# A change to a kernel

A Trainium2 kernel in raw Bass. Each change is traced through the code before it is run; then its result is given, and at the end why.

## The inputs

The reference program's inputs, by name, type and shape:

~~~text
x: float32 [3125, 256]
src: int32 [50000]
dst: int32 [50000]
edge_attr_16: float32 [50000, 16]
edge_type_3: int32 [50000]
node_type_6: int32 [3125]
L0_gnn_Wk: float32 [6, 256, 256]
L0_gnn_bk: float32 [6, 256]
L0_gnn_Wq: float32 [6, 256, 256]
L0_gnn_bq: float32 [6, 256]
L0_gnn_Wv: float32 [6, 256, 256]
L0_gnn_bv: float32 [6, 256]
L0_gnn_relation_pri: float32 [3, 8]
L0_gnn_Wa: float32 [3, 32, 32]
L0_gnn_Wm: float32 [3, 32, 32]
L0_gnn_ln_g: float32 [256]
L0_gnn_ln_b: float32 [256]
L0_mix_Wqkv: float32 [768, 256]
L0_mix_ln1_g: float32 [256]
L0_mix_ln1_b: float32 [256]
L0_mix_W1: float32 [256, 256]
L0_mix_b1: float32 [256]
L0_mix_W2: float32 [256, 256]
L0_mix_b2: float32 [256]
L0_mix_ln2_g: float32 [256]
L0_mix_ln2_b: float32 [256]
L0_ffn_attention_mask: float32 [8, 1, 1, 128]
L0_ffn_wr: float32 [256, 1]
L0_ffn_br: float32 [1]
L0_ffn_w1: float32 [256, 1024]
L0_ffn_b1: float32 [1024]
L0_ffn_w2: float32 [1024, 256]
L0_ffn_b2: float32 [256]
~~~

## The kernel

This version passes the check below. Parts that the changes do not touch are left out, as marked.

~~~python
from contextlib import ExitStack
import numpy as np
import concourse.bass as bass
import concourse.mybir as mybir
F32 = mybir.dt.float32
I32 = mybir.dt.int32
BF16 = mybir.dt.bfloat16
ALU = mybir.AluOpType
ACT = mybir.ActivationFunctionType
AX = mybir.AxisListType.X
RMAX = bass.bass_isa.ReduceOp.max
ds = bass.ds
P = 128
N, D = 3125, 256
C = D // P
H, DK = 8, 32
NTY, ETY = 6, 3
TH = ETY * H
NT = -(-N // P)
NP = NT * P
LAST = N - (NT - 1) * P
NS = (N + NTY * (P - 1)) // P
# ... lines 23 to 32 left out
KW = WN * ETY
# ... lines 34 to 51 left out
BITS, ROUNDS = 4, 8
# ... lines 53 to 55 left out
def build(nc, a, out):
    def scratch(name, shape, dt=F32):
        return nc.dram_tensor(name, shape, dt, kind="Internal").ap()
    kv_d = scratch("kv_scratch", (NP + NS * P, 2 * D))
    q_d = scratch("q_scratch", (NP + NS * P, ETY * D))
# ... lines 61 to 64 left out
    perm_d = scratch("perm_scratch", (NS * P, 1), I32)
    v_d = scratch("edge_v_scratch", (NB, P, BT * D))
    x_d = a["x"]
    q_rows = q_d.rearrange("n (t d) -> (n t) d", d=D)
    with ExitStack() as ctx:
# ... lines 70 to 88 left out
        ident = sb("ident", [P, P])
        identb = sb("identb", [P, P], BF16)
        ones = sb("ones", [P, P])
        wqT = sb("wqT", [P, C, D])
        w1T = sb("w1T", [P, C, D])
        w2T = sb("w2T", [P, C, D])
        vec_names = ["L0_gnn_ln_g", "L0_gnn_ln_b", "L0_mix_ln2_g", "L0_mix_ln2_b", "L0_mix_b2", "L0_ffn_b2"]
        vecs = {n: sb("v_" + n, [P, D]) for n in vec_names}
# ... lines 97 to 103 left out
        bd_m = sb("bd_m", [P, ETY, P])
        iota_n = sb("iota_n", [P, 1])
        nhalf = sb("nhalf", [P, NT])
        kvd = sb("kvd", [P, C, 132])
# ... lines 108 to 111 left out
        mask3 = sb("mask3", [P, ET, ETY], BF16)
# ... lines 113 to 128 left out
        bd_a = big.take(C, ETY, P)
# ... lines 130 to 145 left out
        slot_i = big.take(NS).bitcast(I32)
        slot_j = big.take(NS)
# ... lines 148 to 163 left out
        slot_ty = big.take(NS)
        slot_tyi = big.take(NS).bitcast(I32)
        from_i = big.take(NS).bitcast(I32)
        to_i = big.take(NS).bitcast(I32)
# ... lines 168 to 176 left out
        xgT = edge.take(2, D)
        wq = edge.take(2, C * D)
        qT = edge.take(2, C * P)
        mix_end = big.at
        big.reset(mix_at)
        qmin = big.take(2, D)
        qexp = big.take(2, D)
        qf = big.take(2, D)
        tx = big.take(2, D)
        xh = big.take(2, D)
        x1T = big.take(3, D)
        hT = big.take(2, D)
        assert big.at <= rel_end
        big.reset(xs_at)
        x2m = big.take(2, D)
# ... lines 192 to 196 left out
        tab_kv = edge.take(2, 2 * D)
        tab_q = edge.take(2, ETY * D)
# ... lines 199 to 235 left out
        selT = edge.take(C, ETY, P)
# ... lines 237 to 251 left out
        stg = [big.take(C, ETY, UN * RW) for _ in range(2)]
        keep = big.take(2, UN // CG, D)
        fsp = big.take(C, ETY, NG)
# ... lines 255 to 260 left out
        heads, tails, total = wqT, w1T, w2T
# ... lines 262 to 280 left out
        psum = ctx.enter_context(nc.psum_tensor("ps", [P, 8 * 512], F32))
        ps = [psum[:, i * 512:(i + 1) * 512] for i in range(8)]
# ... lines 283 to 298 left out
        class Tile:
            def __init__(self, i, k, n):
                self.i, self.k, self.n, self.t = i, k, n, 2 * i + k
            def at(self, d):
                j = self.k + d
                v = Tile(self.i + j // 2, j % 2, self.n)
                return None if isinstance(v.t, int) and not 0 <= v.t < self.n else v
        def over(eng, n, body, first=1, more=0, ahead=1):
            for t in range(2 * first):
                body(Tile(t // 2, t % 2, n))
            end = (n - ahead) // 2
            with eng.Fori(first, end) as i:
                body(Tile(i, 0, n))
                body(Tile(i, 1, n))
            for t in range(2 * end, n + more):
                body(Tile(t // 2, t % 2, n))
        def flat(n, body, more=0):
            for t in range(n + more):
                body(Tile(t // 2, t % 2, n))
        def seen(eng, event, tile, unit=1):
            if tile is not None:
                eng.wait_ge(event[tile.k], unit * (tile.i + 1))
        def seen_all(eng, event, n, unit=1):
            seen(eng, event, Tile((n - 1) // 2, (n - 1) % 2, n), unit)
            seen(eng, event, Tile((n - 2) // 2, (n - 2) % 2, n), unit)
# ... lines 324 to 343 left out
        def window_marks(c, dve, dist_t, in_t):
            c(dve.scalar_tensor_tensor(in_t, dist_t, 0.0, valid[:, :], ALU.is_ge, ALU.mult))
            c(dve.scalar_tensor_tensor(in_t, dist_t, float(WN), in_t, ALU.is_lt, ALU.mult))
            c(dve.scalar_tensor_tensor(dist_t, dist_t, float(ETY), typf[:, :], ALU.mult, ALU.add))
            c(dve.scalar_tensor_tensor(dist_t, dist_t, 1.0, in_t, ALU.add, ALU.mult))
            c(dve.tensor_scalar(keyb[:, :], dist_t, -1.0, None, ALU.add))
        def type_marks(c, dve, in_t, tmp):
            for t in range(ETY):
# ... lines 352 to 371 left out
        g_in, g_T, g_Tc, g_w, g_kv, g_kvc, g_q, g_qc, g_qp, g_qpc, g_kvout, g_qout = (
            pair(n) for n in ("g_rows", "g_T", "g_Tc", "g_weights", "g_kv", "g_kvc", "g_q", "g_qc", "g_qp", "g_qpc",
                              "g_kv_stored", "g_q_stored"))
        m_q, m_min, m_exp, m_kf, m_t, m_tx, m_r1, m_rs, m_xh, m_T, m_x1, m_h, m_g, m_y, m_c, m_r2, m_out, m_st = (
            pair(n) for n in ("mix_q", "mix_min", "mix_exp", "mix_kf", "mix_t", "mix_tx", "mix_rstd_1", "mix_shift", "mix_xh",
                              "mix_turned", "mix_x1", "mix_h", "mix_gelu", "mix_y", "mix_stats_2", "mix_rstd_2", "mix_out",
# ... lines 378 to 380 left out
        with nc.Block() as block:
            @block.sync
            def _(sp):
# ... lines 384 to 405 left out
                sp.dma_start(perm_d.rearrange("(j p) o -> j (p o)", p=P), perm_i[0:NS, :]).then_inc(s_pinit, 16)
                qkv = a["mix_WqkvT"].rearrange("(c p) o -> p c o", p=P)
                sp.dma_start(wkvT, qkv[:, :, D:3 * D]).then_inc(s_vec, 16)
                sp.dma_start(wqT[:, :, :], qkv[:, :, 0:D]).then_inc(s_vec, 16)
# ... lines 410 to 427 left out
                for n in vec_names:
                    spread(vecs[n][:, :], a[n].rearrange("(r d) -> r d", r=1), D)
# ... lines 430 to 435 left out
                sp.dma_start(w1T[:, :, :], a["mix_W1T"].rearrange("(c p) o -> p c o", p=P)).then_inc(s_vec, 16)
# ... lines 437 to 443 left out
                for t in range(ETY):
                    sp.dma_start(q_d[N:NP, t * D:(t + 1) * D], rows[LAST:P, NT - 1, :]).then_inc(s_xnst, 16)
# ... lines 446 to 452 left out
                sp.dma_start(perm_i[0:NS, :], perm_d.rearrange("(j p) o -> j (p o)", p=P)).then_inc(s_pback, 16)
# ... lines 454 to 457 left out
                flat(NT, keep_mix)
                seen_all(sp, m_st, NT, 16)
                sp.wait_ge(s_colst, 16 * 5)
                sp.wait_ge(s_xnst, 16 * (5 + ETY))
            @block.gpsimd
            def _(pool):
                c = Chain(pool, pc)
                pool.memset(raw[:, 0:2, ERAW - 1, :], 0)
                pool.memset(raw[:, 2, ERAW - 1, :], ETY)
# ... lines 467 to 470 left out
                c(pool.memset(ident[:, :], 0.0))
                c(pool.affine_select(out=ident[:, :], in_=ident[:, :], compare_op=ALU.not_equal, fill=1.0, base=0,
# ... lines 473 to 477 left out
                c(pool.iota(slot_i, pattern=[[1, NS]], base=0, channel_multiplier=0))
                c(pool.iota(node_i, pattern=[[P, NT]], base=0, channel_multiplier=1))
                pool.tensor_copy(slot_j, slot_i)
                pool.tensor_copy(identb[:, :], ident[:, :])
# ... lines 482 to 496 left out
                for t in range(NT):
                    n = P if t < NT - 1 else LAST
                    pool.indirect_dma_start(perm_d[:, :], bass.IndirectOffsetOnAxis(ap=pos_i[0:n, t:t + 1], axis=0),
# ... lines 500 to 506 left out
                pool.wait_ge(s_perm, 1)
                pool.wait_ge(s_xnst, 16 * (5 + ETY))
                def load(t):
                    if t is None:
                        return
                    seen(pool, g_T, t.at(-2))
# ... lines 513 to 534 stand in the diff
                        return
                    seen(pool, ready, t)
# ... lines 537 to 546 stand in the diff
                    if t is None:
                        return
                    seen(act, T_ps, t.at(-2))
                    seen(act, xn_done, t)
                    settle(act)
                    act.activation(xs[:, ds(t.k, 1), :], rows[:, ds(t.t, 1), :], ACT.Copy).then_inc(xs_done[t.k], 1)
                def front(t):
                    if t is None:
# ... lines 555 to 558 left out
                    act.activation(cols[:, :, ds(t.t * P, P)], chunks(ps[t.k][:, 0:D]), ACT.Copy).then_inc(cols_done[t.k], 1)
                def body(t):
                    front(t.at(1))
                    fixed(t.at(2))
                    seen(act, acc_done, t.at(-2))
                    seen(act, k_ps, t)
                    act.activation(vf[t.k][:, :, 0:P], chunks(ps[4 + t.k][:, 0:D]), ACT.Copy).then_inc(v_done[t.k], 1)
                    seen(act, kf_done, t.at(-2))
                    seen(act, min_done, t)
                    act.activation(kexp[:, t.k, :], kmin[:, t.k, :], ACT.Exp).then_inc(exp_done[t.k], 1)
                act.wait_ge(s_zero, 1)
                fixed(Tile(0, 0, NT))
                fixed(Tile(0, 1, NT))
                front(Tile(0, 0, NT))
                over(act, NT, body, ahead=2)
                def turn_in(t):
                    if t is None:
                        return
                    seen(act, g_q, t.at(-2))
                    seen(act, g_T, t)
                    act.activation(xgT[:, t.k, :], ps[0][:, 0:D], ACT.Copy).then_inc(g_Tc[t.k], 1)
                def weights(t):
                    if t is None:
                        return
                    ty = act.value_load(slot_tyi[0:1, t.t:t.t + 1], min_val=0, max_val=NTY - 1)
                    seen(act, g_q, t.at(-2))
                    settle(act)
                    act.activation(wq[:, t.k, :].rearrange("p (c o) -> p c o", c=C),
                                   wall[:, ds(ty, 1), :, 2 * D:3 * D].rearrange("p a c o -> p (a c) o"), ACT.Copy
                                   ).then_inc(g_w[t.k], 1)
                def q_out(t):
                    if t is None:
                        return
                    seen(act, g_qout, t.at(-2), 16)
# ... lines 593 to 612 stand in the diff
                    seen(act, m_rs, t)
                    seen(act, m_T, t.at(-2))
                    act.activation(xh[:, t.k, :], tx[:, t.k, :], ACT.Identity, bias=nmr[:, t.k:t.k + 1],
                                   scale=rss[:, t.k, 0:1]).then_inc(m_xh[t.k], 1)
                def elu(t):
                    if t is None:
# ... lines 619 to 625 stand in the diff
                def affine(t):
                    if t is None:
                        return
# ... lines 629 to 635 stand in the diff
                    if t is None:
                        return
# ... lines 638 to 652 stand in the diff
                pe.wait_ge(s_tyf, 1)
                pe.transpose(ps[7][:, 0:NT], typ_t[0:NT, :], ident[0:NT, 0:NT]).then_inc(s_tyT, 1)
                pe.wait_ge(s_isty, 1)
                marked = is_ty.rearrange("p y t -> p (y t)")
                pe.matmul(ps[7][:, 0:NTY * NT], tri, marked, start=True, stop=True)
                pe.matmul(ps[7][:, 256:256 + NTY * NT], ones[:, :], marked, start=True, stop=True).then_inc(s_tysum, 1)
                pe.wait_ge(s_rawf, 1)
                for j in range(3):
                    for b in range(ERAW):
                        r = min(P, ET - b * P)
                        ins = pe.transpose(ps[j][:, b * P:b * P + r], rawf[0:r, j, b * P:(b + 1) * P], ident[0:r, 0:r])
# ... lines 664 to 671 left out
                def front(t):
                    if t is None:
# ... lines 674 to 676 left out
                    for ch in range(C):
                        ins = pe.transpose(ps[t.k][:, ch * P:(ch + 1) * P], xs[:, t.k, ch * P:(ch + 1) * P], ident[:, :])
                    ins.then_inc(T_ps[t.k], 1)
                def back(t, n=P):
                    if t is None:
# ... lines 682 to 688 left out
                def body(t):
                    front(t.at(1))
                    back(t.at(-2))
                    seen(pe, xT_done, t)
                    seen(pe, kf_done, t.at(-2))
                    seen(pe, v_done, t.at(-2))
                    for j in range(2):
                        for ch in range(C):
                            ins = pe.matmul(ps[2 + 2 * j + t.k][:, 0:D], xT_s[:, t.k, ch * P:(ch + 1) * P],
                                            wkvT[:, ch, j * D:(1 + j) * D], start=(ch == 0), stop=(ch == C - 1))
                    ins.then_inc(k_ps[t.k], 1)
                front(Tile(0, 0, NT))
                over(pe, NT, body)
                back(Tile((NT - 2) // 2, 1, NT))
                back(Tile((NT - 1) // 2, 0, NT), LAST)
                pe.matmul(ps[6][:, 0:2 * 129], zero[:, 0:P], zero[:, 0:2 * 129], start=False, stop=True).then_inc(s_closed, 1)
                pe.wait_ge(s_permf, 1)
                pe.transpose(ps[7][:, 0:NS], perm_f[0:NS, :], ident[0:NS, 0:NS]).then_inc(s_permT, 1)
                pe.wait_ge(s_perm, 1)
                pe.wait_ge(s_kvd, 1)
                pe.wait_ge(s_w, 48)
                pe.wait_ge(s_pri, 1)
# ... lines 711 to 717 stand in the diff
                    ins.then_inc(g_T[t.k], 1)
# ... lines 719 to 771 stand in the diff
                    if t is None:
                        return
                    seen(pe, m_x1, t)
# ... lines 775 to 781 stand in the diff
                    if t is None:
# ... lines 783 to 811 stand in the diff
                dve.memset(bd_a, 0.0)
                dve.memset(bd_m[:, :, :], 0.0).then_inc(s_bdz, 1)
                dve.wait_ge(s_types, 32)
                dve.wait_ge(s_const, 1)
                dve.tensor_copy(typ_t[0:NT, :], typ_i[0:NT, :]).then_inc(s_tyf, 1)
# ... lines 817 to 871 left out
                dve.tensor_scalar(base_q[:, :], base0, float(ETY), None, ALU.mult)
# ... lines 873 to 890 left out
                def front(t):
                    if t is None:
                        return
                    row = rows[:, ds(t.t, 1), :]
                    dve.tensor_scalar(row, row, mv_all[:, ds(t.t, 1), 0:1].rearrange("p a b -> p (a b)"),
                                      rstd_all[:, ds(t.t, 1)], ALU.subtract, ALU.mult).then_inc(xn_done[t.k], 1)
                def back(t):
                    if t is None:
# ... lines 899 to 903 left out
                def body(t):
                    front(t.at(2))
                    back(t.at(-1))
                    seen(dve, k_ps, t)
                    seen(dve, exp_done, t.at(-2))
                    dve.tensor_scalar(kmin[:, t.k, :], ps[2 + t.k][:, 0:D], 0.0, None, ALU.min).then_inc(min_done[t.k], 1)
                front(Tile(0, 0, NT))
                front(Tile(0, 1, NT))
                over(dve, NT, body, ahead=2)
                back(Tile((NT - 1) // 2, 0, NT))
# ... lines 914 to 916 left out
                dve.tensor_copy(perm_f[0:NS, :], perm_i[0:NS, :]).then_inc(s_permf, 1)
                dve.wait_ge(s_closed, 1)
                for ch in range(C):
                    c(dve.tensor_tensor(kvd[:, ch, 0:P], ps[6][:, ch * 129:ch * 129 + P], hmask[:, 0:P], ALU.mult))
                    c(dve.tensor_copy(zero[:, ch:ch + 1], ps[6][:, ch * 129 + P:ch * 129 + P + 1]))
                    c(dve.tensor_scalar(kvd[:, ch, P:P + 4], hmask[:, P:P + 4], zero[:, ch:ch + 1], None, ALU.mult))
                dve.wait_ge(s_permT, 1)
                c(dve.tensor_copy(to_i, ps[7][:, 0:NS]))
                c(dve.tensor_scalar(from_i, ps[7][:, 0:NS], float(N - 1), None, ALU.min))
                dve.wait_ge(s_vec, 16 * N_VEC)
                dve.wait_ge(s_bd, 16 * (P // DK) * (C + 1))
                c(dve.tensor_tensor(vecs["L0_mix_ln2_b"][:, :], vecs["L0_mix_ln2_b"][:, :], vecs["L0_gnn_ln_b"][:, :], ALU.add))
                c(dve.tensor_scalar(pri[:, :], pri[:, :], float(1.0 / np.sqrt(DK).astype(np.float32)), None, ALU.mult))
                for ch in range(C):
                    m = bd_a[:, ch, :, :].rearrange("p t (h d) -> p t h d", d=DK)
                    ins = dve.tensor_tensor(m, m, pri[:, :].rearrange("p (t h d) -> p t h d", t=ETY, d=1)
                                            [:, :, 4 * ch:4 * ch + 4, :].to_broadcast([P, ETY, 4, DK]), ALU.mult)
                ins.then_inc(s_pri, 1)
                seen_all(dve, xT_done, NT)
# ... lines 936 to 956 stand in the diff
                        return
                    seen(dve, m_r1, t)
                    seen(dve, m_xh, t.at(-2))
# ... lines 960 to 973 stand in the diff
                                         ALU.add))
                    cm(dve.reciprocal(den[:, t.k, :], den[:, t.k, :]))
                    cm(dve.tensor_tensor(tx[:, t.k, :].rearrange("p (c h d) -> p c h d", c=C, d=DK),
                                         t3d[:, :, 0:P].rearrange("p c (h d) -> p c h d", d=DK),
                                         den[:, t.k, :].rearrange("p (c h d) -> p c h d", c=C, d=1).to_broadcast([P, C, 4, DK]),
                                         ALU.mult))
                    cm(dve.tensor_tensor(tx[:, t.k, :], tx[:, t.k, :], rows[:, t.t, :], ALU.add))
                    cm(dve.bn_stats(sts[:, t.k, :], tx[:, t.k, :]))
                    dve.bn_aggr(mvs[:, t.k, :], sts[:, t.k, :]).then_inc(m_tx[t.k], 1)
                def residual(t):
                    if t is None:
# ... lines 985 to 991 stand in the diff
                    if t is None:
                        return
                    seen(dve, m_c, t)
                    cm(dve.scalar_tensor_tensor(x2m[:, t.k, :], x2m[:, t.k, :], mvs[:, 2 + t.k, 0:1], vecs["L0_mix_ln2_g"][:, :],
                                                ALU.subtract, ALU.mult))
                    seen(dve, m_r2, t)
# ... lines 998 to 1011 stand in the diff
        bc, ab, oh, oT, oc, qd, pr, sc, ms, yd, ye, ud, ue = (sem(n) for n in (
            "keys_spread", "distances", "onehotT", "onehot_ps", "onehot", "q_rows", "products", "scores", "messages",
            "rows_summed", "rows_kept", "sums_ps", "sums_kept"))
        mk, mxd, mT, mr, mB, sbt, exd, zz, ws = (sem(n) for n in (
            "marked", "maxima", "maxima_turned", "maxima_known", "maxima_spread", "subtracted", "exponentials",
            "totals", "weights"))
# ... lines 1018 to 1035 left out
        with nc.Block() as block:
            @block.sync
            def _(sp):
                def q_window(g):
                    s, u = g % QRING, g // QRING
                    at_least(sp, qd, g - QRING + 1)
                    for hg in range(2):
                        at = sp.value_load(base_q[0:1, 2 * g + hg:2 * g + hg + 1], min_val=0, max_val=ETY * (NP - KW // ETY - 1))
                        sp.dma_start(qwin[64 * hg:64 * hg + 64, s, :], q_rows[ds(at, 64), :]).then_inc(qin[s], 16)
# ... lines 1045 to 1049 left out
                with sp.If(n > 1):
                    sp.wait_ge(fb_d, 16 * (NB + 1))
                    sp.wait_ge(fb_p, 1)
                    with sp.Fori(0, NPASS) as r:
                        for hg in range(2):
                            with sp.Fori(0, NB) as b:
                                sp.wait_ge(fb_k, (2 * r + hg) * NB + b + 1)
                                settle(sp)
                                sp.dma_start(fb_v.rearrange("p k d -> p (k d)"),
                                             v_d[ds(b, 1), :, :].rearrange("b p d -> p (b d)")).then_inc(fb_h, 16)
            @block.gpsimd
            def _(pool):
                def rows_of(g):
                    s = g % RING
                    at_least(pool, yd, g - RING + 1)
                    for k in range(EG):
                        e = EG * g + k
                        pool.indirect_dma_start(kv[:, s, k, :], None, kv_d[0:N, :],
                                                bass.IndirectOffsetOnAxis(ap=src_i[:, e:e + 1], axis=0)).then_inc(got[s], 16)
# ... lines 1069 to 1072 left out
                for ch in range(C):
                    v = selT[:, ch, :, :].rearrange("p t (g d) -> p t g d", d=DK)
                    c(pool.affine_select(out=v, in_=v, compare_op=ALU.not_equal, fill=1.0, base=-4 * ch,
                                         pattern=[[-H, ETY], [-1, 4], [0, DK]], channel_multiplier=1))
# ... lines 1077 to 1081 left out
                with pool.If(n > 1):
# ... lines 1083 to 1086 left out
                    with pool.Fori(0, NB) as b:
# ... lines 1088 to 1090 left out
                        pool.tensor_copy(fb_idx, src_i[:, ds(b * BT, BT)]).then_inc(fb_l, 1)
                        pool.tensor_copy(fb_idq, fb_qi[:, ds(b * BT, BT)]).then_inc(fb_l, 1)
                        pool.wait_ge(fb_l, 2 * b + 2)
                        settle(pool)
                        for k in range(BT):
                            pool.indirect_dma_start(kv[:, k // EG, k % EG, :], None, kv_d[0:N, :],
                                                    bass.IndirectOffsetOnAxis(ap=fb_idx[:, k:k + 1], axis=0)
                                                    ).then_inc(fb_b, 16)
                            pool.indirect_dma_start(fb_q[:, k, :], None, q_rows[0:N * ETY, :],
                                                    bass.IndirectOffsetOnAxis(ap=fb_idq[:, k:k + 1], axis=0)
                                                    ).then_inc(fb_b, 16)
            @block.scalar
            def _(act):
                def distances(g):
# ... lines 1105 to 1110 left out
                    act.activation(ohT[:, g % 2, :], dist, ACT.Relu, bias=ones[:, 0:1], scale=-1.0).then_inc(oh, 1)
# ... lines 1112 to 1152 left out
                with act.If(n > 1):
                    act.wait_ge(s_zk, 1)
                    act.sem_inc(fb_d, 16)
                    with act.Fori(0, NB) as b:
                        act.wait_ge(fb_b, 16 * 2 * BT * (b + 1))
                        settle(act)
                        act.dma_start(v_d[ds(b, 1), :, :].rearrange("b p (k d) -> p (b k) d", d=D),
# ... lines 1160 to 1163 left out
            def _(pe):
# ... lines 1165 to 1174 left out
                def turn_onehot(g):
# ... lines 1176 to 1178 left out
                    for k in range(2):
                        ins = pe.transpose(oh_ps[:, k * P:(k + 1) * P], ohT[:, g % 2, k * P:(k + 1) * P], ident[:, :])
# ... lines 1181 to 1205 left out
                def turn_sums(g):
# ... lines 1207 to 1209 left out
                    for ch in range(C):
                        ins = pe.transpose(sum_ps[:, ch * P:(ch + 1) * P], ysum[:, ch * P:(ch + 1) * P], ident[:, :])
# ... lines 1212 to 1220 left out
                def turn_maxima(b):
# ... lines 1222 to 1225 left out
                    pe.transpose(ps[1][:, 0:P], mx[:, b % 2, :], ident[:, :]).then_inc(mT, 1)
                def spread_maxima(b):
# ... lines 1228 to 1231 left out
                    pe.matmul(mB_ps, mall[0:TH, b:b + 1].to_broadcast([TH, P]), ident[0:TH, 0:TH],
# ... lines 1233 to 1251 left out
                with pe.If(n > 1):
                    pe.wait_ge(fb_e, 1)
                    pe.transpose(ps[1][:, 0:P], mx[:, 0, :], ident[:, :]).then_inc(fb_e, 1)
                    pe.wait_ge(fb_e, 3)
                    pe.matmul(mB_ps, fb_mT[0:TH, :].to_broadcast([TH, P]), ident[0:TH, 0:TH],
# ... lines 1257 to 1270 left out
            def _(dve):
# ... lines 1272 to 1290 left out
                def mark(b):
# ... lines 1292 to 1295 left out
                    dve.tensor_tensor(s3[:, b % 2, 0:BT * TH].rearrange("p (k t h) -> p k t h", t=ETY, h=H),
                                      scr[:, b % 2, :].rearrange("p (k t h) -> p k t h", t=1, h=H).to_broadcast([P, BT, ETY, H]),
                                      mask3[:, BT * b:BT * (b + 1), :].rearrange("p k (t h) -> p k t h", h=1)
                                      .to_broadcast([P, BT, ETY, H]), ALU.add).then_inc(mk, 1)
# ... lines 1300 to 1318 left out
                def weights(b):
                    if not in_range(2 * b):
                        return
                    dve.wait_ge(exd, b + 1)
                    dve.tensor_reduce(wgt[:, b % 2, :].rearrange("p (k h) -> p k h", h=H),
                                      ex[:, b % 2, :].rearrange("p (k t h) -> p k h t", t=ETY, h=H), AX, ALU.add
                                      ).then_inc(ws, 1)
# ... lines 1326 to 1338 left out
                for b in range(NB + 2):
# ... lines 1340 to 1346 left out
                    weights(b - 1)
# ... lines 1348 to 1353 left out
                with dve.If(n > 1):
                    c1, c2, cw = Chain(dve, fb_v1), Chain(dve, fb_v2), Chain(dve, fb_f2)
                    dve.sem_inc(fb_c, 1)
                    c1(dve.tensor_scalar(fb_in, typf[:, :], float(ETY - 1), None, ALU.min))
                    c1(dve.scalar_tensor_tensor(fb_f, dstf[:, :], float(ETY), fb_in, ALU.mult, ALU.add))
                    dve.tensor_copy(fb_qi, fb_f).then_inc(fb_a, 1)
                    c2.start = 0
                    with dve.Fori(0, NB) as b:
# ... lines 1362 to 1366 left out
                        dve.tensor_reduce(fb_s[:, ds(b * BT, BT), :], k_rows.rearrange("p k (h d) -> p k h d", d=DK), AX,
# ... lines 1368 to 1370 left out
                    c1(dve.tensor_tensor(fb_s3.rearrange("p e (t h) -> p e t h", h=H),
                                         fb_s.rearrange("p e (t h) -> p e t h", t=1).to_broadcast([P, ET, ETY, H]),
                                         mask3[:, :, :].rearrange("p e (t h) -> p e t h", h=1).to_broadcast([P, ET, ETY, H]),
# ... lines 1374 to 1383 left out
                    dve.tensor_reduce(fb_w, fb_s3.rearrange("p e (t h) -> p e h t", t=ETY), AX, ALU.add)
# ... lines 1385 to 1396 left out
                    with dve.Fori(0, NPASS) as r:
                        for hg in range(2):
# ... lines 1399 to 1404 left out
                            with dve.Fori(0, NB) as b:
# ... lines 1406 to 1408 left out
                                dve.tensor_tensor(fb_oh, fb_iota.rearrange("p (k m) -> p k m", k=1).to_broadcast([P, BT, KW + 1]),
                                                  keyb[:, ds(b * BT, BT)].rearrange("p (k m) -> p k m", m=1)
                                                  .to_broadcast([P, BT, KW + 1]), ALU.is_equal)
                                v = fb_v.rearrange("p k (h d) -> p k h d", d=DK)
                                dve.tensor_tensor(v, v, fb_w[:, ds(b * BT, BT), :].rearrange("p k (h d) -> p k h d", d=1)
# ... lines 1414 to 1421 left out
                            cw(dve.tensor_copy(
                                ustore[:, ds(r, 1), :, hg * KW:(hg + 1) * KW].rearrange("p a c k -> p (a c) k"),
# ... lines 1424 to 1441 left out
        x3_T, x3_Tc, h_ps, hd, y_in, y_ok, out_ok, out_st = (sem(n) for n in (
            "xf_turned", "xf_copied", "h_ps", "h", "y_ps", "y", "out", "out_stored"))
# ... lines 1444 to 1452 left out
        def scale(eng, k, ch):
            n, g0 = unit_groups(k), k * UN
            return eng.tensor_tensor(stg[k % 2][:, ch, :, 0:n * RW].rearrange("p t (g m) -> p t g m", g=n),
                                     ustore[:, g0:g0 + n, ch, :].rearrange("p g (m t) -> p t g m", t=ETY),
                                     fsp[:, ch, :, g0:g0 + n].rearrange("p t (g m) -> p t g m", m=1)
                                     .to_broadcast([P, ETY, n, RW]), ALU.mult)
# ... lines 1459 to 1471 left out
        with nc.Block() as block:
# ... lines 1473 to 1529 left out
            def _(pool):
# ... lines 1531 to 1536 left out
                for k in range(NU):
                    at_least(pool, ck_ps, chunks_through(k - 2) if k > 1 else 0)
                    scale(pool, k, 1).then_inc(sc_second, 1)
# ... lines 1540 to 1543 left out
                def load_tails(part):
                    pool.indirect_dma_start(tails[0:HW, part, :], None, agg_d[0:1 + (T_AT - 1 if part else (HALF_AT + 1) * UN * RW), :],
                                            bass.IndirectOffsetOnAxis(ap=tail_i[0:HW, part:part + 1], axis=0)
# ... lines 1547 to 1561 left out
                def gather(t):
# ... lines 1563 to 1565 left out
                    pool.indirect_dma_start(ga[:, t % GR, :], None, agg_d[0:AR, :],
                                            bass.IndirectOffsetOnAxis(ap=node_i3[:, t:t + 1], axis=0)
# ... lines 1568 to 1584 left out
            def _(act):
# ... lines 1586 to 1588 left out
                for ch in range(C):
                    ins = act.activation(fsp[:, ch, :, :].rearrange("p t g -> p (t g)"), ps[1 + ch][:, 0:ETY * NG], ACT.Copy)
# ... lines 1591 to 1605 left out
                def gelu(p, q):
                    w = len(period(p)) * P
                    at_least(act, y_in, min(NT, GT * (p - 1)))
                    act.wait_ge(h_ps, p * NQ + q + 1)
                    for j in range(FS):
                        f = q * FS + j
                        ins = act.activation(fh[:, p % 2, f, 0:w], hslot[q % 2][:, j * GT * P:j * GT * P + w],
                                             ACT.Gelu_apprx_tanh, bias=fb1[:, f:f + 1])
                    ins.then_inc(hd, 1)
                n = puts(0, GT)
                for p in range(NPER + 1):
                    if p < NPER:
                        for q in range(NQ):
                            gelu(p, q)
# ... lines 1620 to 1624 left out
            def _(pe):
# ... lines 1626 to 1633 left out
                for ch in range(C):
                    for t in range(ETY):
# ... lines 1636 to 1638 left out
                for ck in range(NCK):
                    k, n, at = ck // (UN // CG), chunk_groups(ck) * RW, ck % (UN // CG) * CR
                    at_least(pe, ck_kept, ck - 3)
                    for ch, scaled in enumerate((sc_first, sc_second)):
                        pe.wait_ge(scaled, k + 1)
                        for t in range(ETY):
                            ins = pe.matmul(ps[4 + ck % 4][0:n, ch * P:(ch + 1) * P], stg[k % 2][:, ch, t, at:at + n],
                                            bd_m[:, t, :], start=(t == 0), stop=(t == ETY - 1))
# ... lines 1647 to 1658 left out
                def turn(t):
                    pe.wait_ge(x3d, t + 1)
                    at_least(pe, x3_Tc, t - 1)
                    for ch in range(C):
                        ins = pe.transpose(ps[6 + t % 2][:, ch * P:(ch + 1) * P], x3[:, t % XR, ch * P:(ch + 1) * P], ident[:, :])
# ... lines 1664 to 1710 left out
            def _(dve):
# ... lines 1712 to 1773 left out
                for k in range(NU):
                    at_least(dve, ck_ps, chunks_through(k - 2) if k > 1 else 0)
                    scale(dve, k, 0).then_inc(sc_first, 1)
# ... lines 1777 to 1788 left out
                def keep_y(t):
                    dve.wait_ge(y_in, t + 1)
                    dve.tensor_tensor(cols[:, :, t * P:(t + 1) * P], chunks(ps[4 + t % 2][:, 0:D]),
                                      chunks(vecs["L0_ffn_b2"][:, :]), ALU.add).then_inc(y_ok, 1)
                def layer_norms(i):
# ... lines 1794 to 1800 left out
                    if mid:
                        dve.wait_ge(r3, 2 * m + 2)
                        at_least(dve, rwd, m - 2)
                        dve.scalar_tensor_tensor(gb[:, m % 3, :], ga[:, m % GR, :], mv3[:, m % 3, 0:1], vecs["L0_gnn_ln_g"][:, :],
# ... lines 1805 to 1849 left out
                def digit(r):
                    shift = 32 - BITS * (r + 1)
# ... lines 1852 to 1941 left out
~~~

## The check

Each version is built for the chip and then run in the instruction-level simulator with its race detector on. The run must end, and the outputs must be finite and agree with the reference within bounds. A version can fail by a data race, a semaphore race, a deadlock, NaN or inf, wrong values, a read of memory that it has not written, or a refusal by the build. The simulator fills memory that was never written with NaN and refuses most reads of bytes that still belong to an earlier tile.

## Change 1, to the kernel above

~~~diff
--- before.py
+++ after.py
@@ -513,22 +513,18 @@
                     pool.indirect_dma_start(xg[:, t.k, :], None, xn_d[:, :],
                                             bass.IndirectOffsetOnAxis(ap=from_i[:, t.t:t.t + 1], axis=0)
                                             ).then_inc(g_in[t.k], 16)
-                def store(t):
-                    if t is None:
-                        return
-                    where = bass.IndirectOffsetOnAxis(ap=to_i[:, t.t:t.t + 1], axis=0)
+                def where(t):
+                    return bass.IndirectOffsetOnAxis(ap=to_i[:, t.t:t.t + 1], axis=0)
+                def store_kv(t):
+                    if t is None:
+                        return
                     seen(pool, g_kvc, t)
-                    pool.indirect_dma_start(kv_d[:, :], where, tab_kv[:, t.k, :], None).then_inc(g_kvout[t.k], 16)
+                    pool.indirect_dma_start(kv_d[:, :], where(t), tab_kv[:, t.k, :], None).then_inc(g_kvout[t.k], 16)
+                def store_q(t):
+                    if t is None:
+                        return
                     seen(pool, g_qpc, t)
-                    pool.indirect_dma_start(q_d[:, :], where, tab_q[:, t.k, :], None).then_inc(g_qout[t.k], 16)
-                def body(t):
-                    load(t.at(2))
-                    store(t.at(-1))
-                load(Tile(0, 0, NS))
-                load(Tile(0, 1, NS))
-                flat(NS, body, more=1)
-                seen_all(pool, g_kvout, NS, 16)
-                seen_all(pool, g_qout, NS, 16)
+                    pool.indirect_dma_start(q_d[:, :], where(t), tab_q[:, t.k, :], None).then_inc(g_qout[t.k], 16)
                 cm = Chain(pool, pmx)
                 def roots(t, ready, done, n):
                     if t is None:
@@ -537,10 +533,17 @@
                     j = 2 * n + t.k
                     cm(pool.tensor_scalar(rss[:, j, 1:2], mvs[:, j, 1:2], EPS_LN, None, ALU.add))
                     pool.tensor_tensor(rss[:, j, 0:1], rss[:, j, 1:2], nhalf[:, 0:1], ALU.pow).then_inc(done[t.k], 1)
-                def mix(t):
-                    roots(t.at(-5), m_c, m_r2, 1)
-                    roots(t.at(-1), m_tx, m_r1, 0)
-                flat(NT, mix, more=5)
+                load(Tile(0, 0, NS))
+                load(Tile(0, 1, NS))
+                for s in range(NS + 1):
+                    t, m = Tile(s // 2, s % 2, NS), Tile(s // 2, s % 2, NT)
+                    load(t.at(2))
+                    store_kv(t.at(0))
+                    roots(m.at(-1), m_tx, m_r1, 0)
+                    roots(m.at(-4), m_c, m_r2, 1)
+                    store_q(t.at(-1))
+                seen_all(pool, g_kvout, NS, 16)
+                seen_all(pool, g_qout, NS, 16)
             @block.scalar
             def _(act):
                 def fixed(t):
@@ -593,20 +596,15 @@
                     seen(act, g_qp, t)
                     for ch in range(C):
                         ins = act.activation(tab_q[:, t.k, :].rearrange("p (t c n) -> p t c n", c=C, n=P)[:, :, ch, :],
-                                             ps[4 + 2 * t.k + ch][:, 0:ETY * P].rearrange("p (t n) -> p t n", t=ETY),
+                                             ps[3 + ch][:, 0:ETY * P].rearrange("p (t n) -> p t n", t=ETY),
                                              ACT.Copy)
                     ins.then_inc(g_qpc[t.k], 1)
-                def tables(t):
-                    weights(t.at(1))
-                    turn_in(t.at(1))
-                    q_out(t.at(-1))
                 seen_all(act, acc_done, NT)
                 act.wait_ge(s_kvd, 1)
                 act.wait_ge(s_w, 48)
                 act.wait_ge(s_perm, 1)
                 weights(Tile(0, 0, NS))
                 turn_in(Tile(0, 0, NS))
-                flat(NS, tables, more=1)
                 def centre(t):
                     if t is None:
                         return
@@ -619,7 +617,7 @@
                         return
                     seen(act, m_q, t)
                     seen(act, m_exp, t.at(-2))
-                    act.activation(qmin[:, t.k, :], ps[t.k][:, 0:D], ACT.Relu, scale=-1.0).then_inc(m_min[t.k], 1)
+                    act.activation(qmin[:, t.k, :], ps[2][:, 0:D], ACT.Relu, scale=-1.0).then_inc(m_min[t.k], 1)
                     seen(act, m_kf, t.at(-2))
                     seen(act, m_min, t)
                     act.activation(qexp[:, t.k, :], qmin[:, t.k, :], ACT.Exp, scale=-1.0).then_inc(m_exp[t.k], 1)
@@ -629,7 +627,7 @@
                     seen(act, m_T, t)
                     seen(act, m_y, t.at(-3))
                     for ch in range(C):
-                        ins = act.activation(x1T[:, t.t % 3, ch * P:(ch + 1) * P], ps[4][:, ch * P:(ch + 1) * P], ACT.Identity,
+                        ins = act.activation(x1T[:, t.t % 3, ch * P:(ch + 1) * P], ps[6][:, ch * P:(ch + 1) * P], ACT.Identity,
                                              bias=ln1b[:, ch:ch + 1], scale=ln1g[:, ch:ch + 1])
                     ins.then_inc(m_x1[t.k], 1)
                 def gelu(t):
@@ -638,15 +636,18 @@
                     seen(act, m_h, t)
                     seen(act, m_y, t.at(-2))
                     for j in range(C):
-                        ins = act.activation(hT[:, t.k, j * P:(j + 1) * P], ps[5][:, j * P:(j + 1) * P], ACT.Gelu,
+                        ins = act.activation(hT[:, t.k, j * P:(j + 1) * P], ps[7][:, j * P:(j + 1) * P], ACT.Gelu,
                                              bias=b1c[:, j:j + 1])
                     ins.then_inc(m_g[t.k], 1)
-                def mix(t):
-                    centre(t.at(-2))
-                    elu(t if t.t < NT else None)
-                    gelu(t.at(-3))
-                    affine(t.at(-2))
-                flat(NT, mix, more=3)
+                for s in range(NS + 1):
+                    t, m = Tile(s // 2, s % 2, NS), Tile(s // 2, s % 2, NT)
+                    elu(m.at(0))
+                    weights(t.at(1))
+                    gelu(m.at(-3))
+                    centre(m.at(-1))
+                    q_out(t.at(-1))
+                    turn_in(t.at(1))
+                    affine(m.at(-2))
             @block.tensor
             def _(pe):
                 pe.wait_ge(s_const, 1)
@@ -711,7 +712,7 @@
                 def turn_in(t):
                     if t is None:
                         return
-                    seen(pe, g_Tc, t.at(-1))
+                    seen(pe, g_qc, t.at(-1))
                     seen(pe, g_in, t, 16)
                     for ch in range(C):
                         ins = pe.transpose(ps[0][:, ch * P:(ch + 1) * P], xg[:, t.k, ch * P:(ch + 1) * P], ident[:, :])
@@ -719,53 +720,50 @@
                 def by_type(t):
                     if t is None:
                         return
-                    seen(pe, g_qpc, t.at(-2))
+                    seen(pe, g_qpc, t.at(-1))
                     seen(pe, g_qc, t)
                     for ch in range(C):
-                        ins = pe.matmul(ps[4 + 2 * t.k + ch][:, 0:ETY * P], qT[:, t.k, ch * P:(ch + 1) * P],
+                        ins = pe.matmul(ps[3 + ch][:, 0:ETY * P], qT[:, t.k, ch * P:(ch + 1) * P],
                                         bd_a[:, ch, :, :].rearrange("p t m -> p (t m)"), start=True, stop=True)
                     ins.then_inc(g_qp[t.k], 1)
-                def tables(t):
-                    if t.t == NS:
-                        by_type(t.at(-1))
+                def keys_values(t):
+                    if t is None:
                         return
                     ty = pe.value_load(slot_tyi[0:1, t.t:t.t + 1], min_val=0, max_val=NTY - 1)
                     seen(pe, g_Tc, t)
-                    seen(pe, g_kvc, t.at(-2))
+                    seen(pe, g_kvc, t.at(-1))
                     settle(pe)
                     for ch in range(C):
-                        ins = pe.matmul(ps[1 + t.k][:, :], xgT[:, t.k, ch * P:(ch + 1) * P],
+                        ins = pe.matmul(ps[1][:, :], xgT[:, t.k, ch * P:(ch + 1) * P],
                                         wall[:, ds(ty, 1), ch, 0:2 * D].rearrange("p a o -> p (a o)"),
                                         start=(ch == 0), stop=(ch == C - 1))
                     ins.then_inc(g_kv[t.k], 1)
+                def queries(t):
+                    if t is None:
+                        return
                     seen(pe, g_w, t)
-                    seen(pe, g_qc, t.at(-1))
                     for o in range(C):
                         for ch in range(C):
-                            ins = pe.matmul(ps[3][:, o * P:(o + 1) * P], wq[:, t.k, ch * D + o * P:ch * D + (o + 1) * P],
+                            ins = pe.matmul(ps[0][:, o * P:(o + 1) * P], wq[:, t.k, ch * D + o * P:ch * D + (o + 1) * P],
                                             xgT[:, t.k, ch * P:(ch + 1) * P], start=(ch == 0), stop=(ch == C - 1))
                     ins.then_inc(g_q[t.k], 1)
-                    by_type(t.at(-1))
-                    turn_in(t.at(1))
                 turn_in(Tile(0, 0, NS))
-                flat(NS, tables, more=1)
-                seen_all(pe, g_kvc, NS)
-                seen_all(pe, g_qc, NS)
-                seen_all(pe, g_qpc, NS)
                 def mix_q(t):
-                    seen(pe, m_kf, t.at(-2))
+                    if t is None:
+                        return
+                    seen(pe, m_kf, t.at(-1))
                     for o in range(C):
                         for ch in range(C):
-                            ins = pe.matmul(ps[t.k][:, o * P:(o + 1) * P], wqT[:, ch, o * P:(o + 1) * P],
+                            ins = pe.matmul(ps[2][:, o * P:(o + 1) * P], wqT[:, ch, o * P:(o + 1) * P],
                                             cols[:, ch, t.t * P:(t.t + 1) * P], start=(ch == 0), stop=(ch == C - 1))
                     ins.then_inc(m_q[t.k], 1)
                 def mix_t(t):
                     if t is None:
                         return
                     seen(pe, m_kf, t)
-                    seen(pe, m_tx, t.at(-2))
+                    seen(pe, m_tx, t.at(-1))
                     for ch in range(C):
-                        ins = pe.matmul(ps[2 + t.k][:, ch * 132:(ch + 1) * 132], qf[:, t.k, ch * P:(ch + 1) * P], kvd[:, ch, :],
+                        ins = pe.matmul(ps[5][:, ch * 132:(ch + 1) * 132], qf[:, t.k, ch * P:(ch + 1) * P], kvd[:, ch, :],
                                         start=True, stop=True)
                     ins.then_inc(m_t[t.k], 1)
                 def mix_h(t):
@@ -775,7 +773,7 @@
                     seen(pe, m_g, t.at(-1))
                     for o in range(C):
                         for ch in range(C):
-                            ins = pe.matmul(ps[5][:, o * P:(o + 1) * P], w1T[:, ch, o * P:(o + 1) * P],
+                            ins = pe.matmul(ps[7][:, o * P:(o + 1) * P], w1T[:, ch, o * P:(o + 1) * P],
                                             x1T[:, t.t % 3, ch * P:(ch + 1) * P], start=(ch == 0), stop=(ch == C - 1))
                     ins.then_inc(m_h[t.k], 1)
                 def mix_turn(t):
@@ -783,29 +781,33 @@
                         return
                     seen(pe, m_xh, t)
                     seen(pe, m_x1, t.at(-1))
+                    seen(pe, m_c, t.at(-2))
                     for ch in range(C):
-                        ins = pe.transpose(ps[4][:, ch * P:(ch + 1) * P], xh[:, t.k, ch * P:(ch + 1) * P], ident[:, :])
+                        ins = pe.transpose(ps[6][:, ch * P:(ch + 1) * P], xh[:, t.k, ch * P:(ch + 1) * P], ident[:, :])
                     ins.then_inc(m_T[t.k], 1)
                 def mix_y(t):
                     if t is None:
                         return
                     seen(pe, m_g, t)
-                    seen(pe, m_c, t.at(-2))
-                    y_ps = ps[6 + t.k][:, 0:D]
+                    seen(pe, m_x1, t.at(1))
+                    y_ps = ps[6][:, 0:D]
                     pe.matmul(y_ps, hT[:, t.k, 0:P], w2T[:, 0, :], start=True, stop=False)
                     for ch in range(C):
                         pe.matmul(y_ps[:, ch * P:(ch + 1) * P], x1T[:, t.t % 3, ch * P:(ch + 1) * P], ident[:, :],
                                   start=False, stop=False, skip_group_check=True)
                     ins = pe.matmul(y_ps, hT[:, t.k, P:2 * P], w2T[:, 1, :], start=False, stop=True)
                     ins.then_inc(m_y[t.k], 1)
-                def mix(t):
-                    if t.t < NT:
-                        mix_q(t)
-                    mix_t(t.at(-1))
-                    mix_h(t.at(-3))
-                    mix_turn(t.at(-2))
-                    mix_y(t.at(-4))
-                flat(NT, mix, more=4)
+                for s in range(NS + 1):
+                    t, m = Tile(s // 2, s % 2, NS), Tile(s // 2, s % 2, NT)
+                    mix_q(m.at(0))
+                    keys_values(t.at(0))
+                    mix_t(m.at(-1))
+                    mix_h(m.at(-3))
+                    queries(t.at(0))
+                    mix_y(m.at(-4))
+                    by_type(t.at(-1))
+                    turn_in(t.at(1))
+                    mix_turn(m.at(-2))
             @block.vector
             def _(dve):
                 c = Chain(dve, vc)
@@ -936,21 +938,26 @@
                 dve.sem_inc(s_perm, 1)
                 dve.sem_inc(s_kvd, 1)
                 def kv_out(t):
+                    if t is None:
+                        return
                     ty = dve.value_load(slot_tyi[0:1, t.t:t.t + 1], min_val=0, max_val=NTY - 1)
                     seen(dve, g_kvout, t.at(-2), 16)
                     seen(dve, g_kv, t)
                     settle(dve)
-                    dve.tensor_tensor(tab_kv[:, ds(t.k, 1), :], ps[1 + t.k][:, :].rearrange("p (a o) -> p a o", a=1),
+                    dve.tensor_tensor(tab_kv[:, ds(t.k, 1), :], ps[1][:, :].rearrange("p (a o) -> p a o", a=1),
                                       kv_bias[:, ds(ty, 1), :], ALU.add).then_inc(g_kvc[t.k], 1)
+                    return ty
+                def q_bias_in(t, ty):
+                    if t is None:
+                        return
                     seen(dve, g_qp, t.at(-2))
                     seen(dve, g_q, t)
                     settle(dve)
                     dve.tensor_tensor(qT[:, t.k, :].rearrange("p (o n) -> p o n", n=P),
-                                      ps[3][:, 0:C * P].rearrange("p (o n) -> p o n", n=P),
+                                      ps[0][:, 0:C * P].rearrange("p (o n) -> p o n", n=P),
                                       q_bias[:, ds(ty, 1), :].rearrange("p a (o n) -> p (a o) n", n=1)
                                       .to_broadcast([P, C, P]), ALU.add).then_inc(g_qc[t.k], 1)
                 dve.wait_ge(s_bias, 16 * (2 * NTY + 1))
-                flat(NS, kv_out)
                 cm = Chain(dve, vmx)
                 def shift(t):
                     if t is None:
@@ -960,14 +967,16 @@
                     dve.scalar_tensor_tensor(nmr[:, t.k:t.k + 1], mvs[:, t.k, 0:1], -1.0, rss[:, t.k, 0:1], ALU.mult, ALU.mult
                                              ).then_inc(m_rs[t.k], 1)
                 def elu(t):
+                    if t is None:
+                        return
                     seen(dve, m_t, t.at(-2))
                     seen(dve, m_exp, t)
-                    dve.scalar_tensor_tensor(qf[:, t.k, :], ps[t.k][:, 0:D], 0.0, qexp[:, t.k, :], ALU.max, ALU.add
+                    dve.scalar_tensor_tensor(qf[:, t.k, :], ps[2][:, 0:D], 0.0, qexp[:, t.k, :], ALU.max, ALU.add
                                              ).then_inc(m_kf[t.k], 1)
                 def attend(t):
                     if t is None:
                         return
-                    t3d = ps[2 + t.k][:, 0:C * 132].rearrange("p (c m) -> p c m", c=C)
+                    t3d = ps[5][:, 0:C * 132].rearrange("p (c m) -> p c m", c=C)
                     seen(dve, m_t, t)
                     seen(dve, m_xh, t.at(-2))
                     cm(dve.tensor_scalar(den[:, t.k, :].rearrange("p (c h) -> p c h", c=C), t3d[:, :, P:P + 4], EPS_ATTN, None,
@@ -985,7 +994,7 @@
                         return
                     seen(dve, m_y, t)
                     seen(dve, m_out, t.at(-2))
-                    cm(dve.tensor_tensor(x2m[:, t.k, :], ps[6 + t.k][:, 0:D], vecs["L0_mix_b2"][:, :], ALU.add))
+                    cm(dve.tensor_tensor(x2m[:, t.k, :], ps[6][:, 0:D], vecs["L0_mix_b2"][:, :], ALU.add))
                     cm(dve.bn_stats(sts[:, 2 + t.k, :], x2m[:, t.k, :]))
                     dve.bn_aggr(mvs[:, 2 + t.k, :], sts[:, 2 + t.k, :]).then_inc(m_c[t.k], 1)
                 def finish(t):
@@ -998,14 +1007,15 @@
                     seen(dve, m_st, t.at(-2), 16)
                     dve.scalar_tensor_tensor(mo[:, t.k, :], x2m[:, t.k, :], rss[:, 2 + t.k, 0:1], vecs["L0_mix_ln2_b"][:, :],
                                              ALU.mult, ALU.add).then_inc(m_out[t.k], 1)
-                def mix(t):
-                    shift(t.at(-2))
-                    if t.t < NT:
-                        elu(t)
-                    residual(t.at(-5))
-                    attend(t.at(-1))
-                    finish(t.at(-6))
-                flat(NT, mix, more=6)
+                for s in range(NS + 1):
+                    t, m = Tile(s // 2, s % 2, NS), Tile(s // 2, s % 2, NT)
+                    finish(m.at(-5))
+                    ty = kv_out(t.at(0))
+                    elu(m.at(0))
+                    attend(m.at(-1))
+                    q_bias_in(t.at(0), ty)
+                    residual(m.at(-4))
+                    shift(m.at(-1))
         new_stage()
         got = [sem(f"rows_in{k}") for k in range(RING)]
         qin = [sem(f"q_window_in{k}") for k in range(QRING)]
~~~

### Trace

1. The hunks, in order, without judgement.
- Pool: `store` splits into `store_kv` and `store_q`. The separate table loop and `flat(NT, mix, more=5)` become one loop over `range(NS + 1)`. `seen_all` on `g_kvout` and `g_qout` moves to the end.
- ACT: `q_out` reads `ps[3 + ch]`, `elu` reads `ps[2]`, `affine` `ps[6]`, `gelu` `ps[7]`. The loops merge.
- PE: `turn_in` waits on `g_qc(t-1)`. `by_type` uses banks 3 and 4, `keys_values` bank 1, `queries` bank 0 (its `g_qc` wait is removed), `mix_q` bank 2, `mix_t` bank 5, `mix_h` bank 7, `mix_turn` and `mix_y` bank 6. `mix_turn` gains `m_c(t-2)`; `mix_y` loses it and gains `m_x1(t+1)`. Three `seen_all` waits go.
- DVE: `kv_out` splits off `q_bias_in`. Bank indices follow. The loops merge.

2. Sizes. NT = ceil(3125/128) = 25 and NS = (3125 + 762)//128 = 30, so s runs 0..30. `Tile.at` returns None outside 0..n-1. The last trips are: `finish(m.at(-5))` reaches tile 24 at s=29, `residual`, `mix_y` and `roots(...,1)` at s=28, and `q_out`, `by_type` and `store_q` reach tile 29 at s=30. No tile is dropped.

3. Does the merged order deadlock? At trip s, ACT `centre(s-1)` needs `m_rs(s-1)`, which comes from DVE `shift(s-1)`, last in DVE trip s. That sits behind `q_bias_in(s)`, needing PE `queries(s)`, needing `g_w(s)` and `g_Tc(s)` from ACT trip s-1. It also sits behind `residual(s-4)`, needing `mix_y(s-4)`, which needs `m_g(s-4)` and `m_x1(s-3)`, both from ACT trip s-1. Pool gives `m_r1(s-1)` after `store_kv(s)`, which needs `kv_out(s)`. PE `turn_in(s+1)` needs `g_qc(s)`, and `mix_turn(s-2)` needs `m_c(s-4)` and `m_xh(s-2)`. ACT `q_out(s-1)` needs `by_type(s-1)`, whose `g_qc(s-1)` is from DVE trip s-1. Pool `store_q(s-1)` then follows. No edge points to a later trip, and the waits within a trip lead back to trip s-1, so no cycle appears. At s=0 the waits on negative tiles vanish through `tile is not None`.

4. Bank 0, shared by `turn_in` and `queries`. `queries(s)` overwrites the transposes that ACT copied with `g_Tc(s)`; `keys_values(s)` has already waited on `g_Tc(s)`. `turn_in(s+1)` overwrites the queries that DVE read; it waits on `g_qc(s)`. For s=0, 12 and 29 this holds (at s=29 the next tile is None). The removed `g_qc` wait is covered by `turn_in`'s new one.

5. Banks 1, 3, 4. `keys_values(t)` waits on `g_kvc(t-1)` and `by_type(t)` on `g_qpc(t-1)`; each is the reader of the sole earlier content. These are closed.

6. Banks 2, 5, 7. `mix_q(t)` waits on `m_kf(t-1)`; DVE `elu(t-1)` itself waits on `m_exp`, which follows ACT's read of the bank. `mix_t(t)` waits on `m_tx(t-1)`, after all of `attend`. `mix_h(t)` waits on `m_g(t-1)`. All three hold for t=1, 12, 24. First use of these banks follows `s_kvd`, set after the DVE work on the node phase; ACT's reads of the v banks are tied to `v_done`, whose wait in PE `back` lies in left-out lines.

7. SBUF double buffers. `xgT` and `wq` for tile s+1 wait on `g_q(s-1)`, which follows both PE readers. `qT` waits on `g_qp(t-2)`, `qf` on `m_t(t-2)`, `mvs[2+k]` on `m_out(t-2)`. `rss` and `nmr` for tile t follow `attend(t)`, which waits on `m_xh(t-2)`. Whether the mix buffers alias table buffers rests on left-out allocation lines and is not judged.

8. Bank 6, shared by `mix_turn` and `mix_y`. The readers are ACT `affine` (`m_x1`) and DVE `residual` (`m_c`). The steady PE sequence is: trip s issues `mix_y(s-4)`, then `mix_turn(s-2)`. Trip 12: `mix_y(8)` follows `mix_turn(9)` from trip 11 and waits on `m_x1(9)`. `mix_turn(10)` then waits on `m_c(8)`, the reader of `mix_y(8)`. At trip 4, `mix_y(0)` waits on `m_x1(1)`, and `mix_turn(2)` waits on `m_c(0)`. All closed.

9. Does the same cover hold at the tail, where `mix_turn` stops? `mix_turn(24)` issues at s=26 and waits on `m_c(22)`. At s=27, `mix_y(23)` waits on `m_x1(24)` and writes `ps[6][:, 0:D]`; then `mix_turn(m.at(-2))` is tile 25, None. At s=28, `mix_y(24)` writes the same bytes. Its waits are `m_g(24)` and `seen(pe, m_x1, t.at(1))`, where `t.at(1)` is None. The reader of the previous content is `residual(23)`: `dve.tensor_tensor(x2m[...], ps[6][:, 0:D], ...)`, signalled by `m_c(23)`. Nothing in `mix_y(24)` names it.

10. Could an indirect chain order it? `residual(23)` runs in DVE trip 27, after `kv_out(27)` and `q_bias_in(27)`. The PE's latest DVE waits before `mix_y(24)` are `g_qc(27)` in `turn_in(28)` and `g_kvc(27)` in `keys_values(28)`; both signals precede `residual(23)` on the DVE. `g_qc(28)` is waited on only by `turn_in(29)`, after `mix_y(24)`. Via ACT: `m_g(24)` comes from `gelu(24)`, waiting on `m_h(24)` and `m_y(22)`; `g_w(28)` and `g_Tc(28)` wait on PE signals; `q_out(26)` needs `g_qp(26)` and `g_qout(24)`, and store 24 is in Pool trip 25. Via Pool: `g_in(28)` comes from `load(28)` in trip 26, before Pool's `roots` on `m_c(23)`. No path carries `m_c(23)` to the PE.

11. Old code put each parity in its own bank and had `seen(pe, m_c, t.at(-2))` in `mix_y`; with one bank the needed event is tile 23's. The Trainium skill's PSUM page says a TensorE write and a VectorE read of one bank and quadrant are not arbitrated by the hardware and need a semaphore; here both touch all quadrants of bank 6.

12. Weighing: no deadlock, shape or unwritten-read fault shows. The unordered pair in bank 6, `mix_y(24)` against `residual(23)`, exists on every run as a missing edge, though timing may often keep the two apart. Wrong values would need actual overlap, so a detector working on ordering should report first. The forecast is a data race at the tail of the mix pipeline.

Verdict before the run: it fails with a data race (chance of passing: 8 in 100).

### Result

The version failed with a data race.

~~~text
PsumBankConflict: PSUM bank conflict (core 0): PE WRITE(ps) and the earlier DVE READ(ps) both use PSUM bank 6, partitions 0-31, and nothing orders them: the earlier instruction is DVE instruction #587 and engine PE is only synchronized with DVE instructions through #586.
Prior Instruction I-6260 : DVE TensorTensor wait:S[s1_mix_out1]>=11 out=[dt.float32@big_set+33836:[[36984, 128], [1, 256]]] in=[dt.float32@ps_set+3072:[[4096, 128], [1, 256]], dt.float32@v_L0_mix_b2_set:[[256, 128], [1, 256]]] op=AluOpType.add  update:S[s1_mix_step]++1
Current Instruction I-4192 :  PE Matmult wait:S[s1_mix_gelu0]>=13 out=[dt.float32@ps_set+3072:[[4096, 128], [1, 256]]] in=[dt.float32@w2T_set:[[512, 128], [1, 256]], dt.float32@big_set+30220:[[36984, 128], [1, 128]]] start_tensor_calc=True stop_tensor_calc=False tile_size=(128, 128) tile_position=(0, 0) 
~~~

## Trying a fix

Step 9 found it. PE's `mix_gelu0`>=13 is `m_g(24)`, so the Matmult is `mix_y(24)`; DVE's `mix_out1`>=11 is `m_out(21)`, so #587 is `residual(23)`, both on bank 6. Missing is `m_c(23)`; a wait in `mix_y` on its previous tile supplies it.

~~~diff
--- before.py
+++ after.py
@@ -791,4 +791,5 @@
                     seen(pe, m_g, t)
                     seen(pe, m_x1, t.at(1))
+                    seen(pe, m_c, t.at(-1))
                     y_ps = ps[6][:, 0:D]
                     pe.matmul(y_ps, hT[:, t.k, 0:P], w2T[:, 0, :], start=True, stop=False)
~~~

Up to tile 23, `mix_turn(t+1)` has already waited on `m_c(t-1)`, so the new wait adds nothing there. At tile 24 it holds PE until `residual(23)` of DVE trip 27 is done, which needs only `m_y(23)` and `m_out(21)`, both from earlier work, so no cycle arises. The other banks wait on their previous tile. What remains is a fault after trip 28 or in left-out lines that this one hid; a pass is likely. Chance of passing: 88 in 100.

The patched version passed the check.

The run confirms that one wait in `mix_y` closes the fault; the patched version was not run on a chip. It cures it: the wait is new only at tile 24, and the single bank and merged loop stay. It gives up `mix_y(24)` starting before `residual(23)` ends. "needs only `m_y(23)` and `m_out(21)`" is false: queue order also puts `residual(23)` behind `q_bias_in(27)`, which waits on `g_q(27)`; that signal comes from PE trip 27, before `mix_y(24)`, so it closes no cycle.

## Why change 1 failed

The deciding rule, that two engines may not touch one bank and quadrant unordered, is in the message and on the Trainium skill's PSUM page. Before the change, `ps[6 + t.k]` gave each parity its own bank, so `m_c(t-2)` sufficed.

A run on a chip could go wrong: the page says the hardware does not arbitrate, and the write could also replace sums not yet read. Whether they overlap in time was not run.

The trace in hindsight. Steps 9 and 10 decided it: the tail, where `mix_turn` stops, and the search for an indirect order through ACT, Pool and the DVE.

Step 10 has one false word: "`g_qc(28)` is waited on only by `turn_in(29)`". `by_type(28)` waits on it too, in trip 29; both come after `mix_y(24)`, so the finding stands. Step 12's "Wrong values would need actual overlap" is too narrow: a `mix_y(24)` that ran wholly before `residual(23)` would leave it tile 24's sums to read.

Step 6 left the `v_done` wait of `back` to unprinted lines, and step 7 left buffer aliasing to them. The patched version, which differs from the failing one by one wait, passed, which supports both and the absence of a deadlock in step 3.

To carry over. When results that alternated between two PSUM banks are moved into one bank shared with another step, check that each write is ordered, by its own wait or through another step's, after every read of what the bank held before, and run the last trips by hand, where the other step no longer issues the wait that covered it.
